# Expert stage: the high and low fp32r halves of the gated hidden activations divided among ScalarE, VectorE and GpSimd

A Trainium2 kernel in raw Bass, reviewed for correctness before it was run.

## The reference

~~~python
import numpy as np
import jax
import jax.numpy as jnp
def _softmax(x, axis=-1):
    return jax.nn.softmax(x, axis=axis)
def _gelu(x):
    return jax.nn.gelu(x, approximate=True)
def _silu(x):
    return jax.nn.silu(x)
def _sigmoid(x):
    return jax.nn.sigmoid(x)
def _layernorm(x, axis=-1, eps=1e-05):
    m = jnp.mean(x, axis=axis, keepdims=True)
    v = jnp.var(x, axis=axis, keepdims=True)
    return (x - m) / jnp.sqrt(v + eps)
def _scatter_add(tgt, idx, src, axis=0):
    return tgt.at[idx].add(src)
def _segment_sum(src, seg, n):
    return jax.ops.segment_sum(src, seg, n)
kernel_name = 'mk_lm_tower_d1_tok_ids256_r4_a0cb89'
def setup_inputs(seed: int=0):
    np.random.seed(seed)
    _w = jnp.asarray
    def _rec_inputs():
        import jax
        import jax.numpy as jnp
        _rk = jax.random.key(seed)
        x = jax.random.randint(jax.random.fold_in(_rk, 1), (8, 512), 0, 64, jnp.int32)
        return x
    x = _rec_inputs()
    def _L0_tok_setup():
        import jax, jax.numpy as jnp
        import numpy as np
        D_MODEL = 128
        N_LAYERS = 4
        VOCAB = 64
        SEQ = 512
        BATCH = 8
        EPS = 1e-05
        def _ln(x, g, b):
            mu = jnp.mean(x, axis=-1, keepdims=True)
            var = jnp.mean(jnp.square(x - mu), axis=-1, keepdims=True)
            return (x - mu) * jax.lax.rsqrt(var + EPS) * g + b
        def _fast_memory(x, mask, W_upd, b_upd, W_f, b_f, decay_param):
            decay = jax.nn.sigmoid(decay_param[0])
            u = jnp.einsum('bsd,de->bse', x, W_upd) + b_upd
            u_t = jnp.swapaxes(u, 0, 1)
            m_t = jnp.swapaxes(mask, 0, 1)[..., None]
            def step(mem, inp):
                u_i, msk = inp
                new = decay * mem + u_i
                mem = msk * new + (1.0 - msk) * mem
                return (mem, mem)
            mem0 = jnp.zeros((x.shape[0], x.shape[2]), x.dtype)
            _, mems = jax.lax.scan(step, mem0, (u_t, m_t))
            mems = jnp.swapaxes(mems, 0, 1)
            return jnp.einsum('bsd,de->bse', mems, W_f) + b_f
        key = jax.random.key(seed)
        ks = jax.random.split(key, 16)
        d, dff = (D_MODEL, 4 * D_MODEL)
        s = 0.02
        inp = {'tokens': jax.random.randint(ks[0], (BATCH, SEQ), 0, VOCAB, dtype=jnp.int64), 'emb': jax.random.normal(ks[1], (VOCAB, d), jnp.float32) * s, 'W_upd': jax.random.normal(ks[2], (d, d), jnp.float32) * s, 'b_upd': jnp.zeros((d,), jnp.float32), 'W_f': jax.random.normal(ks[3], (d, d), jnp.float32) * s, 'b_f': jnp.zeros((d,), jnp.float32), 'decay_param': jnp.zeros((1,), jnp.float32), 'norm_g': jnp.ones((d,), jnp.float32), 'norm_b': jnp.zeros((d,), jnp.float32), 'cms_ln_g': jnp.ones((N_LAYERS, d), jnp.float32), 'cms_ln_b': jnp.zeros((N_LAYERS, d), jnp.float32), 'cms_W1': jax.random.normal(ks[4], (N_LAYERS, d, dff), jnp.float32) * s, 'cms_b1': jnp.zeros((N_LAYERS, dff), jnp.float32), 'cms_W2': jax.random.normal(ks[5], (N_LAYERS, dff, d), jnp.float32) * s, 'cms_b2': jnp.zeros((N_LAYERS, d), jnp.float32), 'head_W': jax.random.normal(ks[6], (d, VOCAB), jnp.float32) * s, 'head_b': jnp.zeros((VOCAB,), jnp.float32)}
        return inp
    _L0_tok_all = _L0_tok_setup()
    _L0_tok_in = {k: v for k, v in _L0_tok_all.items() if k in ('emb', 'W_upd', 'b_upd', 'W_f', 'b_f', 'decay_param', 'norm_g', 'norm_b', 'cms_ln_g', 'cms_ln_b', 'cms_W1', 'cms_b1', 'cms_W2', 'cms_b2', 'head_W', 'head_b')}
    del _L0_tok_all
    def _L0_attn_setup():
        import jax, jax.numpy as jnp
        import numpy as np
        DIM = 64
        HEADS = 4
        DIM_HEAD = 32
        NUM_MEM = 4
        HIDDEN = HEADS * DIM_HEAD
        SCALE = DIM_HEAD ** (-0.5)
        def rmsnorm(x, g):
            n = jnp.linalg.norm(x, axis=-1, keepdims=True)
            return x / jnp.maximum(n, 1e-12) * g * x.shape[-1] ** 0.5
        key = jax.random.key(seed)
        ks = jax.random.split(key, 8)
        B, N = (4, 4096)
        return {'x': jax.random.normal(ks[0], (B, N, DIM), jnp.float32), 't': jax.random.normal(ks[1], (B,), jnp.float32), 'w_qkv': jax.random.normal(ks[2], (DIM, 3 * HIDDEN), jnp.float32) * 0.02, 'mem_kv': jax.random.normal(ks[3], (2, HEADS, DIM_HEAD, NUM_MEM), jnp.float32), 'w_out': jax.random.normal(ks[4], (HIDDEN, DIM), jnp.float32) * 0.02, 'b_out': jnp.zeros((DIM,), jnp.float32), 'g_out': jnp.ones((DIM,), jnp.float32), 'g_pre': jnp.ones((DIM,), jnp.float32)}
    _L0_attn_all = _L0_attn_setup()
    _L0_attn_in = {k: v for k, v in _L0_attn_all.items() if k in ('t', 'w_qkv', 'mem_kv', 'w_out', 'b_out', 'g_out', 'g_pre')}
    del _L0_attn_all
    def _L0_ffn_setup():
        import jax, jax.numpy as jnp
        import numpy as np
        E = 8
        K = 2
        D = 64
        H = 128
        DOUT = 64
        EPS = 1e-05
        key = jax.random.key(seed)
        ks = jax.random.split(key, 9)
        s = 0.02
        return {'x': jax.random.normal(ks[0], (4, 2048, D), jnp.float32), 'gamma': 1.0 + 0.05 * jax.random.normal(ks[1], (D,), jnp.float32), 'beta': 0.05 * jax.random.normal(ks[2], (D,), jnp.float32), 'Wr': 0.01 * jax.random.normal(ks[3], (D, E), jnp.float32), 'br': jnp.zeros((E,), jnp.float32), 'W1': s * jax.random.normal(ks[4], (E, D, H), jnp.float32), 'b1': s * jax.random.normal(ks[5], (E, H), jnp.float32), 'W2': s * jax.random.normal(ks[6], (E, H, DOUT), jnp.float32), 'b2': s * jax.random.normal(ks[7], (E, DOUT), jnp.float32)}
    _L0_ffn_all = _L0_ffn_setup()
    _L0_ffn_in = {k: v for k, v in _L0_ffn_all.items() if k in ('gamma', 'beta', 'Wr', 'br', 'W1', 'b1', 'W2', 'b2')}
    del _L0_ffn_all
    return {'x': x, 'L0_tok_emb': _L0_tok_in['emb'], 'L0_tok_W_upd': _L0_tok_in['W_upd'], 'L0_tok_b_upd': _L0_tok_in['b_upd'], 'L0_tok_W_f': _L0_tok_in['W_f'], 'L0_tok_b_f': _L0_tok_in['b_f'], 'L0_tok_decay_param': _L0_tok_in['decay_param'], 'L0_tok_norm_g': _L0_tok_in['norm_g'], 'L0_tok_norm_b': _L0_tok_in['norm_b'], 'L0_tok_cms_ln_g': _L0_tok_in['cms_ln_g'], 'L0_tok_cms_ln_b': _L0_tok_in['cms_ln_b'], 'L0_tok_cms_W1': _L0_tok_in['cms_W1'], 'L0_tok_cms_b1': _L0_tok_in['cms_b1'], 'L0_tok_cms_W2': _L0_tok_in['cms_W2'], 'L0_tok_cms_b2': _L0_tok_in['cms_b2'], 'L0_tok_head_W': _L0_tok_in['head_W'], 'L0_tok_head_b': _L0_tok_in['head_b'], 'L0_attn_t': _L0_attn_in['t'], 'L0_attn_w_qkv': _L0_attn_in['w_qkv'], 'L0_attn_mem_kv': _L0_attn_in['mem_kv'], 'L0_attn_w_out': _L0_attn_in['w_out'], 'L0_attn_b_out': _L0_attn_in['b_out'], 'L0_attn_g_out': _L0_attn_in['g_out'], 'L0_attn_g_pre': _L0_attn_in['g_pre'], 'L0_ffn_gamma': _L0_ffn_in['gamma'], 'L0_ffn_beta': _L0_ffn_in['beta'], 'L0_ffn_Wr': _L0_ffn_in['Wr'], 'L0_ffn_br': _L0_ffn_in['br'], 'L0_ffn_W1': _L0_ffn_in['W1'], 'L0_ffn_b1': _L0_ffn_in['b1'], 'L0_ffn_W2': _L0_ffn_in['W2'], 'L0_ffn_b2': _L0_ffn_in['b2']}
def reference(x, L0_tok_emb, L0_tok_W_upd, L0_tok_b_upd, L0_tok_W_f, L0_tok_b_f, L0_tok_decay_param, L0_tok_norm_g, L0_tok_norm_b, L0_tok_cms_ln_g, L0_tok_cms_ln_b, L0_tok_cms_W1, L0_tok_cms_b1, L0_tok_cms_W2, L0_tok_cms_b2, L0_tok_head_W, L0_tok_head_b, L0_attn_t, L0_attn_w_qkv, L0_attn_mem_kv, L0_attn_w_out, L0_attn_b_out, L0_attn_g_out, L0_attn_g_pre, L0_ffn_gamma, L0_ffn_beta, L0_ffn_Wr, L0_ffn_br, L0_ffn_W1, L0_ffn_b1, L0_ffn_W2, L0_ffn_b2):
    import jax
    import jax.numpy as jnp
    def _L0_tok_ref(tokens, emb, W_upd, b_upd, W_f, b_f, decay_param, norm_g, norm_b, cms_ln_g, cms_ln_b, cms_W1, cms_b1, cms_W2, cms_b2, head_W, head_b):
        import jax, jax.numpy as jnp
        import numpy as np
        D_MODEL = 128
        N_LAYERS = 4
        VOCAB = 64
        SEQ = 512
        BATCH = 8
        EPS = 1e-05
        def _ln(x, g, b):
            mu = jnp.mean(x, axis=-1, keepdims=True)
            var = jnp.mean(jnp.square(x - mu), axis=-1, keepdims=True)
            return (x - mu) * jax.lax.rsqrt(var + EPS) * g + b
        def _fast_memory(x, mask, W_upd, b_upd, W_f, b_f, decay_param):
            decay = jax.nn.sigmoid(decay_param[0])
            u = jnp.einsum('bsd,de->bse', x, W_upd) + b_upd
            u_t = jnp.swapaxes(u, 0, 1)
            m_t = jnp.swapaxes(mask, 0, 1)[..., None]
            def step(mem, inp):
                u_i, msk = inp
                new = decay * mem + u_i
                mem = msk * new + (1.0 - msk) * mem
                return (mem, mem)
            mem0 = jnp.zeros((x.shape[0], x.shape[2]), x.dtype)
            _, mems = jax.lax.scan(step, mem0, (u_t, m_t))
            mems = jnp.swapaxes(mems, 0, 1)
            return jnp.einsum('bsd,de->bse', mems, W_f) + b_f
        mask = (tokens != 0).astype(emb.dtype)
        x = emb[tokens]
        x = x + _fast_memory(x, mask, W_upd, b_upd, W_f, b_f, decay_param)
        x = _ln(x, norm_g, norm_b)
        for i in range(N_LAYERS):
            h = _ln(x, cms_ln_g[i], cms_ln_b[i])
            h = jax.nn.gelu(jnp.einsum('bsd,df->bsf', h, cms_W1[i]) + cms_b1[i], approximate=False)
            h = jnp.einsum('bsf,fd->bsd', h, cms_W2[i]) + cms_b2[i]
            x = x + h
        return jnp.einsum('bsd,dv->bsv', x, head_W) + head_b
    def _L0_attn_ref(x, t, w_qkv, mem_kv, w_out, b_out, g_out, g_pre):
        import jax, jax.numpy as jnp
        import numpy as np
        DIM = 64
        HEADS = 4
        DIM_HEAD = 32
        NUM_MEM = 4
        HIDDEN = HEADS * DIM_HEAD
        SCALE = DIM_HEAD ** (-0.5)
        def rmsnorm(x, g):
            n = jnp.linalg.norm(x, axis=-1, keepdims=True)
            return x / jnp.maximum(n, 1e-12) * g * x.shape[-1] ** 0.5
        b, n, c = x.shape
        xn = rmsnorm(x, g_pre)
        qkv = xn @ w_qkv
        q, k, v = jnp.split(qkv, 3, axis=-1)
        def to_heads(z):
            return z.reshape(b, n, HEADS, DIM_HEAD).transpose(0, 2, 3, 1)
        q, k, v = map(to_heads, (q, k, v))
        mk = jnp.broadcast_to(mem_kv[0], (b, HEADS, DIM_HEAD, NUM_MEM))
        mv = jnp.broadcast_to(mem_kv[1], (b, HEADS, DIM_HEAD, NUM_MEM))
        k = jnp.concatenate([mk, k], axis=-1)
        v = jnp.concatenate([mv, v], axis=-1)
        q = jax.nn.softmax(q, axis=-2) * SCALE
        k = jax.nn.softmax(k, axis=-1)
        context = jnp.einsum('bhdn,bhen->bhde', k, v)
        out = jnp.einsum('bhde,bhdn->bhen', context, q)
        out = out.transpose(0, 3, 1, 2).reshape(b, n, HIDDEN)
        out = rmsnorm(out @ w_out + b_out, g_out)
        return out + x
    def _L0_ffn_ref(x, gamma, beta, Wr, br, W1, b1, W2, b2):
        import jax, jax.numpy as jnp
        import numpy as np
        E = 8
        K = 2
        D = 64
        H = 128
        DOUT = 64
        EPS = 1e-05
        mu = jnp.mean(x, axis=-1, keepdims=True)
        var = jnp.mean(jnp.square(x - mu), axis=-1, keepdims=True)
        xn = (x - mu) * jax.lax.rsqrt(var + EPS) * gamma + beta
        logits = jnp.einsum('bsd,de->bse', xn, Wr) + br
        top_vals, top_idx = jax.lax.top_k(logits, K)
        w = jax.nn.softmax(top_vals, axis=-1)
        w_full = jnp.einsum('bsk,bske->bse', w, jax.nn.one_hot(top_idx, E, dtype=w.dtype))
        y = jnp.zeros(x.shape[:-1] + (DOUT,), x.dtype)
        for e in range(E):
            h = jax.nn.gelu(jnp.einsum('bsd,dh->bsh', xn, W1[e]) + b1[e], approximate=False)
            y_e = jnp.einsum('bsh,hd->bsd', h, W2[e]) + b2[e]
            y = y + y_e * w_full[..., e, None]
        return y
    h = _L0_tok_ref(x, L0_tok_emb, L0_tok_W_upd, L0_tok_b_upd, L0_tok_W_f, L0_tok_b_f, L0_tok_decay_param, L0_tok_norm_g, L0_tok_norm_b, L0_tok_cms_ln_g, L0_tok_cms_ln_b, L0_tok_cms_W1, L0_tok_cms_b1, L0_tok_cms_W2, L0_tok_cms_b2, L0_tok_head_W, L0_tok_head_b)
    h = h + _L0_attn_ref(_layernorm(h, axis=-1), L0_attn_t, L0_attn_w_qkv, L0_attn_mem_kv, L0_attn_w_out, L0_attn_b_out, L0_attn_g_out, L0_attn_g_pre)
    h = h + _L0_ffn_ref(_layernorm(h, axis=-1), L0_ffn_gamma, L0_ffn_beta, L0_ffn_Wr, L0_ffn_br, L0_ffn_W1, L0_ffn_b1, L0_ffn_W2, L0_ffn_b2)
    return h
_drawn_inputs = setup_inputs
def setup_inputs(seed=0):
    import zlib
    import numpy as np
    out = dict(_drawn_inputs(seed))
    spreads = {'L0_tok_b_upd': (0.0, 0.1),
     'L0_tok_b_f': (0.0, 0.1),
     'L0_tok_norm_g': (1.0, 0.2),
     'L0_tok_norm_b': (0.0, 0.1),
     'L0_tok_cms_ln_g': (1.0, 0.6),
     'L0_tok_cms_ln_b': (0.0, 0.8),
     'L0_tok_cms_b1': (0.0, 0.1),
     'L0_tok_cms_b2': (0.0, 0.1),
     'L0_tok_head_b': (0.0, 0.1),
     'L0_attn_b_out': (0.0, 0.1),
     'L0_attn_g_out': (1.0, 0.2),
     'L0_attn_g_pre': (1.0, 0.6),
     'L0_ffn_br': (0.0, 1.331)}
    factors = {'L0_tok_W_upd': 6.573,
     'L0_attn_mem_kv': 8.0,
     'L0_ffn_gamma': 8.0,
     'L0_ffn_beta': 8.0,
     'L0_ffn_Wr': 4.211,
     'L0_ffn_W1': 5.876,
     'L0_ffn_b1': 8.0,
     'L0_ffn_W2': 5.302,
     'L0_ffn_b2': 20.973}
    for name, (base, spread) in spreads.items():
        noise = np.random.default_rng([zlib.crc32(name.encode()), seed]).standard_normal(out[name].shape)
        drawn = base * np.exp(spread * noise) if base else spread * noise
        out[name] = jnp.asarray(drawn.astype(out[name].dtype))
    for name, factor in factors.items():
        out[name] = (out[name] * factor).astype(out[name].dtype)
    return out
~~~

## The kernel before

This version passed the check below.

Parts that the change does not touch are left out, as marked.

~~~python
import concourse.bass as bass
from concourse import mybir
from contextlib import ExitStack
fp32 = mybir.dt.float32
fp32r = mybir.dt.float32r
i32 = mybir.dt.int32
u32 = mybir.dt.uint32
ALU = mybir.AluOpType
ACT = mybir.ActivationFunctionType
AX = mybir.AxisListType
P = 128
B, S, V = 8, 512, 64
NT = S // P
D, L = 128, 4
F = 4 * D // P
D2 = 64
HEADS, DH, NMEM = 4, 32, 4
E = 8
EPS = 1e-5
FREE = 1
TURN_OWN = 20 + 4 * NT
SKEW = 3
AHEAD = 5
HALF = B // 2
W1_STEP = 6
GATES_BANK = (4, 6, 7, 4, 7, 7, 7, 7)
LOGITS_BANK = (0, 5)
HEAD_BANK = (2, 3, 6, 7)
Z_ROW = 4
W1_BANK = (5, 0, 1, 2)
TOKC = B
C_BUPD, C_BF, C_NG, C_NB = 0, 1, 2, 3
C_LNG, C_LNB, C_B2 = 4, 8, 12
C_B1 = 16
C_GPRE, C_GAMMA, C_BETA = 32, 33, 34
C_EB1 = 35
C_MK = 43
NCOL = 47
R_HEADB, R_BOUT, R_GOUT, R_BR, R_DECAY = 0, 64, 128, 192, 200
NROW = 201
K_ID, K_CEN, K_BLK, K_II, K_BACK8, K_VOC, K_SEL, K_HALF = 0, 128, 256, 384, 448, 456, 457, 465
NCON = 466
class Own:
    def __init__(self, engine, semaphore):
        self.engine, self.semaphore, self.base, self.n = engine, semaphore, 0, 0
    def inc(self, instruction):
        instruction.then_inc(self.semaphore, 1)
        self.n += 1
        return self.base + self.n
    def wait(self, value):
        self.engine.wait_ge(self.semaphore, value)
    def enter(self, i, per_turn, first=0):
        self.start, self.per_turn = self.base + self.n, per_turn
        self.base, self.n = i * per_turn + (self.start - first * per_turn), 0
    def leave(self, turns):
        assert self.n == self.per_turn, (self.n, self.per_turn)
        self.base, self.n = self.start + turns * self.per_turn, 0
def build(nc, tok_in, emb_in, wupd_in, wf_in, w1_in, w2_in, headw_in, cols_in, rows_in, cons_in,
          wqkv_in, wout_in, memv_in, wr_in, ew1_in, ew2_in, eb2_in, out_hbm):
    ctx = ExitStack()
    with ctx:
        def sb(name, shape, dt=fp32):
            return ctx.enter_context(nc.sbuf_tensor(name, shape, dt))
        def sem(name):
            return ctx.enter_context(nc.semaphore(name))
# ... lines 66 to 144 left out
        KEXP = S + NMEM
# ... lines 146 to 162 left out
        R = B * NT
# ... lines 164 to 170 left out
        NSLOT = 4
        hg = hid[:, 0, :, :]
        hw = hid[:, 1, :, :]
        hw_hi = w_cur[:, :, :, :, :].rearrange("p w f h n -> p (w f h n)")
        y_sb = scratch[:, 0:2, :]
        t_sb = tbuf[:, :, :]
        def hw_lo(s):
            return (xn_hi, xn_lo)[s // 2][:, s % 2, :]
        ps = ctx.enter_context(nc.psum_tensor("ps", [P, 8, 512], fp32))
        bank = [ps[:, n, :] for n in range(8)]
        YB, TB, BB = 4, 6, 7
# ... lines 182 to 209 left out
        hhi_ready, hlo_ready, mm2_done = sem("hhi_ready"), sem("hlo_ready"), sem("mm2_done")
        w1_loaded = [sem(f"w1_loaded{f}") for f in range(F)]
        w2_loaded = sem("w2_loaded")
        head_done, h0_ready, mv0_ready = sem("head_done"), sem("h0_ready"), sem("mv0_ready")
        s0_ready = sem("s0_ready")
        z_ready, zhi_ready, zlo_ready = sem("z_ready"), sem("zhi_ready"), sem("zlo_ready")
        res_ready = sem("residual_ready")
        z_t, zt_ready = sem("z_transposed"), sem("zt_ready")
        k_done, qv_done = sem("k_done"), sem("qv_done")
        kmax_ready, kexp_ready, v_ready = sem("kmax_ready"), sem("kexp_ready"), sem("v_ready")
        qsub_ready, qexp_ready, qn_ready = sem("qsub_ready"), sem("qexp_ready"), sem("qn_ready")
        k_t, kt_ready, q_t, qt_ready = sem("k_t"), sem("kt_ready"), sem("q_t"), sem("qt_ready")
        ctx_done, ctm_ready, m_done, m_ready = (sem("ctx_done"), sem("ctm_ready"), sem("m_done"),
                                                sem("m_ready"))
        o_done, o_ready, mvo_ready, r2_ready = (sem("o_done"), sem("o_ready"), sem("mvo_ready"),
                                                sem("r2_ready"))
        h1_ready, mv1_ready, s1_ready = sem("h1_ready"), sem("mv1_ready"), sem("s1_ready")
        ez_ready, ezhi_ready, ezlo_ready = sem("ez_ready"), sem("ezhi_ready"), sem("ezlo_ready")
        ez_t, ezt_ready, eza_ready = sem("ez_t"), sem("ezt_ready"), sem("eza_ready")
        lt_done, lt_copied = sem("lt_done"), sem("lt_copied")
        router_done, gap_ready, gate_tanh = sem("router_done"), sem("gap_ready"), sem("gate_tanh")
        gates_ready, gates_t, gates_copied = sem("gates_ready"), sem("gates_t"), sem("gates_copied")
        pad_zeroed = sem("pad_zeroed")
        e1_done, wb_done, eg_done = sem("e1_done"), sem("wb_done"), sem("eg_done")
        hw_ready, hwhi_ready, hwlo_ready = sem("hw_ready"), sem("hwhi_ready"), sem("hwlo_ready")
        e2_done, y_done, y_copied = sem("e2_done"), sem("y_done"), sem("y_copied")
        yt_done, out_ready = sem("yt_done"), sem("out_ready")
        stored = [sem("stored0"), sem("stored1")]
        def per_tile(ap, width):
            return ap.unsqueeze(2).broadcast_to([P, NT, width])
        def tiles(ap, width=D2):
            return ap.rearrange("p (t c) -> p t c", c=width)
        def at(buf, b):
            return buf[:, bass.ds(b, 1), :].rearrange("p o n -> p (o n)")
        def at_stat(buf, b, c):
            return buf[:, bass.ds(b, 1), :, c].rearrange("p o t -> p (o t)")
        def row64(first):
            return rows[:, first:first + D2].unsqueeze(1).broadcast_to([P, NT, D2])
        def qv_view(k):
            both = ps[:, 4 * k + 2:4 * k + 4, :].rearrange("p a n -> p (a n)")
            return both.rearrange("p (t w c) -> p t w c", t=NT, w=2)
        block = ctx.enter_context(nc.Block())
        @block.sync
        def _(sp):
            def load(name, dst, src):
                sp.dma_start(dst, src).then_inc(ld[name], 16)
            def load_tokens(c):
                piece = slice(c * (B * S // TOKC), (c + 1) * (B * S // TOKC))
                sp.dma_start(toks[:, piece], tok_in[piece].partition_broadcast(P)).then_inc(ld_tok[c], 16)
# ... lines 259 to 280 left out
            for n in (1, L):
# ... lines 282 to 285 left out
                if n == 1:
                    for f in range(F):
                        sp.dma_start(w_cur[:, 0, f, :, :].bitcast(fp32), w_all[:, 0, 0, f, :, :]).then_inc(w1_loaded[f], 16)
                    sp.dma_start(w_cur[:, 1, :, :, :].bitcast(fp32), w_all[:, 0, 1, :, :, :]).then_inc(w2_loaded, 16)
            with sp.Fori(1, L) as l:
                for f in range(F):
                    sp.wait_ge(mm1_done, l * (B * F) + (f + 1 - F))
# ... lines 293 to 295 left out
                sp.dma_start(w_cur[:, 1, :, :, :].bitcast(fp32),
                             w_all[:, bass.ds(l, 1), 1, :, :, :]).then_inc(w2_loaded, 16)
            with sp.Fori(0, B // 2) as g:
                for k in range(2):
                    sp.wait_ge(out_ready, g * 2 + (k + 1) + FREE)
# ... lines 301 to 306 left out
        def _(pool):
# ... lines 308 to 311 left out
            def w2_lo(l):
                pool.wait_ge(w2_hi_ready, l + 1)
                pool.tensor_tensor(w_all[:, l, 1, :, 1, :].bitcast(fp32r),
                                   w2_raw[:, l, :].rearrange("p (f n) -> p f n", f=F),
                                   w_all[:, l, 1, :, 0, :], ALU.subtract).then_inc(w2_lo_ready, 1)
            def inverse_root_of_pair(n):
                pool.wait_ge(stats_ready, n + 2 + FREE)
# ... lines 319 to 331 left out
                pool.tensor_tensor(rstd[:, n % 4:n % 4 + 2, :], vi[:, :, 0, :], twos, ALU.mult).then_inc(rstd_ready, 2)
            def inverse_root_of_row(n, slot):
                pool.wait_ge(stats_ready, n + 1 + FREE)
                st, vi = stats6[:, slot, :, :], var_in[:, slot, :, :]
                own.inc(pool.tensor_tensor(vi[:, 0, :], st[:, :, 1], st[:, :, 4], ALU.subtract))
                v = own.inc(pool.tensor_tensor(vi[:, 1, :], st[:, :, 2], st[:, :, 5], ALU.add))
                own.wait(v)
# ... lines 339 to 345 left out
                own.wait(v)
                pool.tensor_tensor(rstd[:, slot, :], vi[:, 0, :], two[:, 0:NT], ALU.mult).then_inc(rstd_ready, 1)
            pool.wait_ge(mhalf_set, 1)
            inverse_root_of_pair(0)
# ... lines 350 to 357 left out
            for n in range(2):
                inverse_root_of_row(B + n, n % 4)
            with pool.Fori(0, L) as l:
                own.enter(l, B * 6)
                for i in range(B):
# ... lines 363 to 369 left out
            def residual_base(b, k):
# ... lines 371 to 373 left out
                v = own.inc(pool.tensor_tensor(tiles(xc[:, k, :]), tiles(at(h0, b)), per_tile(at_stat(mv0, b, 0), D2),
                                               ALU.subtract))
                own.wait(v)
                v = own.inc(pool.tensor_tensor(tiles(xc[:, k, :]), tiles(xc[:, k, :]),
# ... lines 378 to 391 left out
                own.wait(v)
                pool.tensor_tensor(r2[:, k, :], e2o[:, k, 0, :], mhalf[:, 0:NT], ALU.pow).then_inc(r2_ready, 1)
            def expert_norm(b, k):
                pool.wait_ge(mv1_ready, b + 1)
                alone(pool, "pool")
                v = own.inc(pool.tensor_scalar(t1s[:, k, :], mv1[:, k, :, 1], 1.0 + EPS, EPS * EPS, ALU.mult, ALU.add))
                own.wait(v)
                pool.tensor_tensor(s1[:, k, :], t1s[:, k, :], mhalf[:, 0:NT], ALU.pow).then_inc(s1_ready, 1)
            def pool_turn(g, more):
                for k in range(2):
                    output_norm(g * 2 + k, k)
                for k in range(2):
                    expert_norm(g * 2 + k, k)
                if more:
                    for k in range(2):
                        residual_base(g * 2 + (k + 2), k)
            for k in range(2):
                residual_base(k, k)
            pool.memset(w_pad[:, :, 4 * E:P], 0.0).then_inc(pad_zeroed, 1)
            with pool.Fori(0, B // 2 - 1) as g:
                own.enter(g, 2 * 8)
                pool_turn(g, True)
                own.leave(B // 2 - 1)
            pool_turn(B // 2 - 1, False)
        @block.scalar
        def _(act):
            act.preload_act_table(ACT.Gelu)
            act.wait_ge(ld["rows"], 16)
            act.activation(small[:, 0:1], rows[:, R_DECAY:R_DECAY + 1], ACT.Tanh, scale=0.5).then_inc(tanh_done, 1)
            def decays(n):
                act.wait_ge(decay_done, n + 1)
                if n >= 2:
                    act.wait_ge(scanned, n - 1 + FREE)
                act.activation(scratch[:, 2 + n % 2, :], bank[n % 2], ACT.Copy).then_inc(decay_copied, 1)
            def affine(n):
                act.wait_ge(normed, n + 1 + FREE)
                act.activation(x[:, n, :], x[:, n, :], ACT.Identity, bias=cols[:, C_NB:C_NB + 1],
                               scale=cols[:, C_NG:C_NG + 1]).then_inc(x0_ready, 1)
            def w1_in(l):
                act.activation(scratch[:, 4 + l, :], w1_raw[:, l, :], ACT.Copy,
                               scale=cols[:, C_LNG + l:C_LNG + l + 1]).then_inc(w1_scaled, 1)
            def w2_hi(l):
                act.activation(w_all[:, l, 1, :, 0, :].bitcast(fp32r),
                               w2_raw[:, l, :].rearrange("p (f n) -> p f n", f=F), ACT.Copy).then_inc(w2_hi_ready, 1)
            def w1_hi(l):
                act.wait_ge(w1_centred, l + 1)
                act.activation(w_all[:, l, 0, :, 0, :].bitcast(fp32r),
                               bank[W1_BANK[l]].rearrange("p (f n) -> p f n", f=F),
                               ACT.Copy).then_inc(w1_hi_ready, 1)
            act.wait_ge(ld["cols"], 16)
            for n in range(B + 4):
# ... lines 443 to 447 left out
                if n >= 4:
                    affine(n - 4)
                if n >= W1_STEP + 1 and n - W1_STEP - 1 < L:
                    w1_hi(n - W1_STEP - 1)
                if n >= W1_STEP - 1 and n - W1_STEP + 1 < L:
                    w1_in(n - W1_STEP + 1)
                if n >= 4 and n - 4 < L:
                    w2_hi(n - 4)
            act.wait_ge(folds_ready, 1)
            def xhi(j, i):
                act.wait_ge(normed, j + (B + 1) + FREE)
                act.activation(xn_hi[:, i % 2, :], xn[:, i % 2, :], ACT.Copy).then_inc(xhi_ready, 1)
            xhi(0, 0)
            with act.Fori(0, L) as l:
                for i in range(B):
                    j = l * B + i
                    if i == 0:
                        xhi(j + 1, i + 1)
                    for f in range(F):
# ... lines 467 to 470 left out
                        if f % 2:
                            act.wait_ge(gelu_done, j * F + (f + 1))
                            act.activation(hid_hi[:, i % 2, f - 1:f + 1, :], hid[:, i % 2, f - 1:f + 1, :],
                                           ACT.Copy).then_inc(hhi_ready, 1)
                        if f == 1 and 0 < i < B - 1:
                            xhi(j + 1, i + 1)
                xhi(l * B + B, 0)
            def z_hi(b, k):
                act.wait_ge(z_ready, b + 1)
                act.activation(tiles(zst[:, k, :], 2 * D2)[:, :, 0:D2].bitcast(fp32r), tiles(zf[:, k, :]),
                               ACT.Copy).then_inc(zhi_ready, 1)
            def z_turned(b, k):
                act.wait_ge(z_t, b + 1)
                act.activation(zt[:, k, :], bank[4 * k], ACT.Copy).then_inc(zt_ready, 1)
            def exp_k(b, k):
                act.wait_ge(kmax_ready, b + 1)
# ... lines 487 to 493 left out
            def copy_v(b, k):
                act.wait_ge(qsub_ready, b + 1)
                act.activation(tiles(v_sb[:, k, :], P), qv_view(k)[:, :, 1, :], ACT.Copy).then_inc(v_ready, 1)
            def k_turned(b, k):
                act.wait_ge(k_t, b + 1)
                act.activation(kT[:, k, :], bank[4 * k], ACT.Copy)
                act.activation(memT[0:NMEM, k, :], bank[4 * k + 1][0:NMEM, 0:P], ACT.Copy).then_inc(kt_ready, 1)
            def q_turned(b, k):
                act.wait_ge(q_t, b + 1)
                act.activation(qT[:, k, :], bank[4 * k], ACT.Copy).then_inc(qt_ready, 1)
            def attended(b, k):
                act.wait_ge(o_done, b + 1)
                alone(act, "act")
                act.activation(at(h1, b), bank[4 * k + 1][:, 2 * P:4 * P], ACT.Copy).then_inc(o_ready, 1)
            def ez_hi(b, k):
                act.wait_ge(ez_ready, b + 1)
                alone(act, "act")
                act.activation(tiles(zst1[:, bass.ds(b * S, S)], 2 * D2)[:, :, 0:D2].bitcast(fp32r),
                               tiles(zf[:, k, :]), ACT.Copy).then_inc(ezhi_ready, 1)
            def act_pair(steps, b):
                for step in steps:
                    for k in range(2):
                        step(b + k, k)
            def act_turn(g, more, before):
                now, nxt, prev = g * 2, g * 2 + 2, g * 2 - 2
                if more:
                    act_pair((z_hi,), nxt)
                act_pair((q_turned, attended), now)
                if before:
                    act_pair((ez_hi,), prev)
                if more:
                    act_pair((z_turned, exp_k, k_turned, exp_q, copy_v), nxt)
            act.preload_act_table(ACT.Exp)
# ... lines 527 to 529 left out
            for dst, src, gain in ((wqkv_g[:, :], wqkv_raw[:, :], C_GPRE), (wr_g[:, :], wr_raw[:, :], C_GAMMA),
                                   (ew1_raw[:, :], ew1_raw[:, :], C_GAMMA)):
                act.activation(dst, src, ACT.Copy, scale=cols[:, gain:gain + 1]).then_inc(late_scaled, 1)
            act.activation(ew2[:, :, 0, :], ew2_raw[:, :, :], ACT.Copy)
            act.activation(eb2_hi[:, :], eb2_raw[:, :], ACT.Copy)
            act.wait_ge(late_scaled, 3)
            act.activation(wqkv[:, 0, :], wqkv_g[:, :], ACT.Copy).then_inc(late_hi_ready, 1)
            act.activation(wr[:, 0, :], wr_g[:, :], ACT.Copy)
            act.activation(ew1[:, 0, :], ew1_raw[:, :], ACT.Copy).then_inc(late_hi_ready, 1)
            act_pair((z_hi, z_turned, exp_k, k_turned, exp_q, copy_v), 0)
            act_turn(0, True, False)
            with act.Fori(1, B // 2 - 1) as g:
                act_turn(g, True, True)
            def expert_z_turned(b):
                act.wait_ge(ez_t, b + 1)
                act.activation(z_all[:, b * S:(b + 1) * S], bank[2 + b % 2], ACT.Copy).then_inc(eza_ready, 1)
            def logits_out(b):
                act.wait_ge(lt_done, b + 1)
                if b >= 2:
                    act.wait_ge(router_done, b - 1)
                act.activation(lt_sb[0:2 * E, b % 2, :], bank[6 + b % 2][0:2 * E, :], ACT.Copy).then_inc(lt_copied, 1)
            def gate(half):
                r = slice(half * R // 2, (half + 1) * R // 2)
# ... lines 553 to 564 left out
                logits_out(b)
            act.preload_act_table(ACT.Gelu)
            for step in (expert_z_turned, logits_out):
                for b in (HALF, HALF + 1):
                    step(b)
            gate(0)
            act_pair((ez_hi,), B - 2)
            for step in (expert_z_turned, logits_out):
                for b in (HALF + 2, HALF + 3):
                    step(b)
            def copy_gates(b):
                act.wait_ge(gates_t, b + 1)
                act.activation(wT_all[:, b * S:(b + 1) * S], bank[GATES_BANK[b]],
                               ACT.Copy).then_inc(gates_copied, 1)
            def copy_sum(g, k):
                act.wait_ge(y_done, g * 2 + (k + 1))
                act.activation(y_sb[:, k, :], bank[6 + k], ACT.Copy).then_inc(y_copied, 1)
            def gelu(g, m):
                act.wait_ge(e1_done, g * (2 * E) + (m + 1))
                act.activation(hg[:, m % NSLOT, :], bank[m % 4], ACT.Gelu,
                               bias=eb1_fold[:, m % E:m % E + 1]).then_inc(eg_done, 1)
            def hidden_hi(g, m):
                slot = m % NSLOT
                act.wait_ge(hw_ready, g * (2 * E) + (m + 1))
                act.activation(hw_hi[:, slot * S:(slot + 1) * S], hw[:, slot, :], ACT.Copy).then_inc(hwhi_ready, 1)
            def act_job(g, m, more):
                if m < 2 * E or more:
                    gelu(g, m)
                if m <= 2 * E or more:
                    hidden_hi(g, m - 1)
            def act_experts(g, more):
                for m in range(AHEAD, 2 * E + AHEAD):
                    act_job(g, m, more)
                    if m == E + 4:
                        copy_sum(g, 0)
                    if m == 2 * E + 3:
                        copy_sum(g, 1)
            for b in range(HALF):
                copy_gates(b)
            gate(1)
            for m in range(4):
                gelu(0, m)
            hidden_hi(0, 0)
            gelu(0, 4)
            hidden_hi(0, 1)
            copy_gates(HALF)
            hidden_hi(0, 2)
            copy_gates(HALF + 1)
            hidden_hi(0, 3)
            copy_gates(HALF + 2)
            copy_gates(HALF + 3)
            with act.Fori(0, B // 2 - 1) as g:
                act_experts(g, True)
            act_experts(B // 2 - 1, False)
        @block.vector
        def _(dve):
            own = Own(dve, own_dve)
            for free in (stats_ready, normed, scanned, out_ready):
                dve.sem_inc(free, FREE)
            dve.wait_ge(embt_done, 1)
            dve.tensor_copy(embT, bank[6][:, 0:P]).then_inc(embt_copied, 1)
            dve.wait_ge(ld["cols"], 16)
            dve.wait_ge(u_done, 1)
            v = own.inc(dve.tensor_scalar(uT, bank[7][:, 0:P], cols[:, C_BUPD:C_BUPD + 1], None, ALU.add))
            own.wait(v)
            dve.memset(xn[:, 0, 2 * P:2 * P + 1], 0.0).then_inc(u_ready, 1)
            dve.memset(xn[:, 0, 2 * P + V:2 * P + V + 1], 0.0).then_inc(u_ready, 1)
            dve.wait_ge(tanh_done, 1)
            dve.wait_ge(ld["cons"], 16)
            own.inc(dve.tensor_scalar(small[:, 1:2], small[:, 0:1], 0.5, 0.5, ALU.mult, ALU.add))
            own.inc(dve.tensor_scalar(small[:, 2:3], small[:, 0:1], -0.5, 0.5, ALU.mult, ALU.add))
# ... lines 636 to 654 left out
            own.wait(v)
            dve.tensor_tensor(tab[V:P], tab_full[V:P], tab_hi[V:P].bitcast(fp32), ALU.subtract).then_inc(tables_ready, 1)
            def row_stats(slot, waited):
                dve.wait_ge(x_t, waited)
                for t in range(NT):
                    last = dve.bn_stats(stats6[:, slot, t, :], bank[TB][:, t * P:(t + 1) * P])
                last.then_inc(stats_ready, 1)
            def one_hot(n):
# ... lines 663 to 679 left out
            def w1_lo(l):
                dve.wait_ge(w1_hi_ready, l + 1)
                dve.tensor_tensor(w_all[:, l, 0, :, 1, :].bitcast(fp32r),
                                  bank[W1_BANK[l]].rearrange("p (f n) -> p f n", f=F),
                                  w_all[:, l, 0, :, 0, :], ALU.subtract).then_inc(w1_lo_ready, 1)
            one_hot(0)
            one_hot(1)
# ... lines 687 to 709 left out
            def x_lo(j, i):
                dve.wait_ge(xhi_ready, j + 1)
                dve.tensor_tensor(xn_lo[:, i % 2, :], xn[:, i % 2, :], xn_hi[:, i % 2, :].bitcast(fp32),
                                  ALU.subtract).then_inc(xlo_ready, 1)
            def h_lo(j, i, p):
                dve.wait_ge(hhi_ready, j * 2 + (p + 1))
                dve.tensor_tensor(hid_lo[:, i % 2, 2 * p:2 * p + 2, :], hid[:, i % 2, 2 * p:2 * p + 2, :],
                                  hid_hi[:, i % 2, 2 * p:2 * p + 2, :].bitcast(fp32),
                                  ALU.subtract).then_inc(hlo_ready, 1)
            def residual(j, i, l):
                dve.wait_ge(mm2_done, j + 1)
# ... lines 721 to 758 left out
            def qkv_lo():
                dve.wait_ge(late_hi_ready, 1)
                dve.tensor_tensor(wqkv[:, 1, :], wqkv_g[:, :], wqkv[:, 0, :].bitcast(fp32),
                                  ALU.subtract).then_inc(wqkv_ready, 1)
            def expert_lo():
                dve.wait_ge(late_hi_ready, 2)
# ... lines 765 to 775 left out
                dve.tensor_tensor(ew1[:, 1, :], ew1_raw[:, :], ew1[:, 0, :].bitcast(fp32),
                                  ALU.subtract).then_inc(late_weights, 1)
            def row_moments(src, st, out):
                for t in range(NT):
# ... lines 780 to 795 left out
            def z_lo(b, k):
                dve.wait_ge(zhi_ready, b + 1)
                st = tiles(zst[:, k, :], 2 * D2)
                dve.tensor_tensor(st[:, :, D2:2 * D2].bitcast(fp32r), tiles(zf[:, k, :]), st[:, :, 0:D2],
                                  ALU.subtract).then_inc(zlo_ready, 1)
            def max_k(b, k):
                dve.wait_ge(k_done, b + 1)
# ... lines 803 to 812 left out
            def sub_q(b, k, v):
                own.wait(v)
                dve.tensor_tensor(q_sb[:, k, :].rearrange("p (t h d) -> p t h d", t=NT, h=HEADS), q_heads(k),
                                  qmax[:, k, :].rearrange("p (t h) -> p t h", h=HEADS).unsqueeze(3)
                                  .broadcast_to([P, NT, HEADS, DH]), ALU.subtract).then_inc(qsub_ready, 1)
            def q_by_head(k):
                return q_sb[:, k, :].rearrange("p (a d) -> p a d", d=DH)
# ... lines 820 to 874 left out
            def expert_z_lo(b, k):
# ... lines 876 to 878 left out
                dve.tensor_tensor(st[:, :, D2:2 * D2].bitcast(fp32r), tiles(zf[:, k, :]), st[:, :, 0:D2],
                                  ALU.subtract).then_inc(ezlo_ready, 1)
            def both(step, b):
                for k in range(2):
                    step(b + k, k)
            def both_own(step, b, each=1):
                v = own.base + own.n
                for k in range(2):
                    step(b + k, k, v - each * (1 - k))
            def dve_turn(g, more, before):
                now, nxt, prev = g * 2, g * 2 + 2, g * 2 - 2
                both(sum_q, now)
# ... lines 891 to 945 left out
            dve_turn(0, True, False)
            with dve.Fori(1, B // 2 - 1) as g:
                own.enter(g, TURN_OWN, 1)
                dve_turn(g, True, True)
# ... lines 950 to 953 left out
            def each(ap):
                return ap.unsqueeze(2).broadcast_to([P, R // 2, E])
            def top_two(half):
                r = slice(half * R // 2, (half + 1) * R // 2)
# ... lines 958 to 970 left out
                chain(dve.reduce_max(top[:, 2, r], l, AX.X))
                dve.tensor_tensor(top[:, 4, r], top[:, 0, r], top[:, 2, r], ALU.subtract).then_inc(gap_ready, 1)
                chain(dve.tensor_tensor(e2, l, each(top[:, 2, r]), ALU.is_equal))
                chain(dve.tensor_tensor(e2, e2, later, ALU.mult))
                chain(dve.reduce_max(top[:, 3, r], e2, AX.X))
                own.inc(dve.tensor_tensor(o2, e2, each(top[:, 3, r]), ALU.is_equal))
            def weights(half):
# ... lines 978 to 981 left out
                chain(dve.tensor_scalar(top[:, 7, r], top[:, 5, r], -0.5, 0.5, ALU.mult, ALU.add))
                own.inc(dve.tensor_tensor(o1, o1, each(top[:, 6, r]), ALU.mult))
                chain(dve.tensor_tensor(o2, o2, each(top[:, 7, r]), ALU.mult))
                chain(dve.tensor_tensor(w, o1, o2, ALU.add))
                for c in range(2):
                    w5 = w_pad[:, r, c * 2 * E:(c + 1) * 2 * E]
                    v = own.inc(dve.tensor_copy(w5[:, :, 0:E].bitcast(fp32r), w))
                for c in range(2):
                    w5 = w_pad[:, r, c * 2 * E:(c + 1) * 2 * E]
                    own.wait(v - 1 + c)
                    dve.tensor_tensor(w5[:, :, E:2 * E].bitcast(fp32r), w, w5[:, :, 0:E],
                                      ALU.subtract).then_inc(gates_ready, 1)
            both(expert_centred, B - 2)
            top_two(0)
            both_own(expert_z, B - 2)
            both(expert_z_lo, B - 2)
            weights(0)
            top_two(1)
            weights(1)
            def dve_job(g, m, more):
                n = g * (2 * E) + m
                if m < 2 * E or more:
                    dve.wait_ge(eg_done, n + 1)
                    dve.wait_ge(wb_done, n + 1)
                    dve.tensor_tensor(hw[:, m % NSLOT, :], hg[:, m % NSLOT, :], bank[4 + m % 2],
                                      ALU.mult).then_inc(hw_ready, 1)
                if m >= 1 and (m <= 2 * E or more):
                    slot = (m - 1) % NSLOT
                    dve.wait_ge(hwhi_ready, n)
                    dve.tensor_tensor(hw_lo(slot), hw[:, slot, :], hw_hi[:, slot * S:(slot + 1) * S].bitcast(fp32),
                                      ALU.subtract).then_inc(hwlo_ready, 1)
            def output(g, k):
                b = g * 2 + k
                dve.wait_ge(yt_done, b + 1)
                dve.tensor_tensor(at(h1, b), bank[6 + k][:, 0:NT * D2], at(h1, b), ALU.add).then_inc(out_ready, 1)
            def dve_experts(g, more):
                for m in range(AHEAD, 2 * E + AHEAD):
                    dve_job(g, m, more)
                    if m == E + 4:
                        output(g, 0)
                output(g, 1)
            for m in range(AHEAD):
                dve_job(0, m, True)
            with dve.Fori(0, B // 2 - 1) as g:
                dve_experts(g, True)
            dve_experts(B // 2 - 1, False)
        @block.tensor
        def _(pe):
            def mm(out, lhsT, rhs, start=True, stop=True):
                return pe.matmul(out, lhsT, rhs, start=start, stop=stop)
            pe.wait_ge(ld["cons"], 16)
            pe.wait_ge(ld["emb"], 16)
            pe.transpose(bank[6][:, 0:P], emb2, ident).then_inc(embt_done, 1)
            pe.wait_ge(ld["wupd"], 16)
            pe.wait_ge(embt_copied, 1)
# ... lines 1037 to 1042 left out
            def turn(src, ready, count, n):
# ... lines 1044 to 1047 left out
                last.then_inc(x_t, 1)
            def broadcast(slot, n):
                pe.wait_ge(rstd_ready, n + 1)
                pe.wait_ge(normed, n + FREE)
                for t in range(NT):
                    last = pe.transpose(bank[BB][:, t * P:(t + 1) * P], rstd[:, slot, t:t + 1].broadcast_to([P, P]), ident)
                last.then_inc(rstd_bc, 1)
            def look_up(n):
# ... lines 1056 to 1073 left out
            def centre_w1(l):
# ... lines 1075 to 1077 left out
                elif l == 3:
                    pe.wait_ge(scanned, B - 1 + FREE)
                else:
                    pe.wait_ge(decay_copied, B - 2 + l)
                mm(bank[W1_BANK[l]], centre, scratch[:, 4 + l, :]).then_inc(w1_centred, 1)
# ... lines 1083 to 1269 left out
            for k in range(2):
                k_transposes(k, k)
            with pe.Fori(0, B // 2 - 1) as g:
                pe_turn(g)
            last_turn()
# ... lines 1275 to 1288 left out
                    bias_sum(g, m)
            def hidden(g, m):
                n, e = g * (2 * E) + m, m % E
                z_b = z_all[:, bass.ds(g * (2 * S) + m // E * S, S)]
                if m >= 4:
                    pe.wait_ge(eg_done, n - 3)
                mm(bank[m % 4], ew1[:, 0, e * P:(e + 1) * P], z_b, stop=False)
                mm(bank[m % 4], ew1[:, 1, e * P:(e + 1) * P], z_b, start=False).then_inc(e1_done, 1)
            def spread_gates(g, m):
                n, e = g * (2 * E) + m, m % E
                if m >= 2:
                    pe.wait_ge(hw_ready, n - 1)
                    alone(pe, "pe")
                mm(bank[4 + m % 2], sel[:, e:e + 1].broadcast_to([P, P]),
                   wT_all[:, bass.ds(g * (2 * S) + m // E * S, S)]).then_inc(wb_done, 1)
            def bias_sum(g, m):
                if m:
                    pe.wait_ge(out_ready, g * 2 + (m // E - 1 + FREE))
                    alone(pe, "pe")
                mm(bank[6 + m // E % 2], eb2[:, :], wT_all[:, bass.ds(g * (2 * S) + m // E * S, S)], stop=False)
            def second_products(g, m):
                n = g * (2 * E) + m
                k, e, slot = m // E % 2, m % E, m % NSLOT
                w = ew2[:, e, :, :].rearrange("p h n -> p (h n)")
                pe.wait_ge(hwlo_ready, n + 1)
                mm(bank[6 + k], w, hw_hi[:, slot * S:(slot + 1) * S], start=False, stop=False)
                last = mm(bank[6 + k], w, hw_lo(slot), start=False, stop=e == E - 1)
                if e == E - 1:
                    last.then_inc(y_done, 1)
            def turn_sum(g, k):
                pe.wait_ge(y_copied, g * 2 + (k + 1))
                for t in range(NT):
                    last = mm(bank[6 + k][:, t * D2:(t + 1) * D2], y_sb[:, k, t * P:(t + 1) * P], stack2)
                last.then_inc(yt_done, 1)
            def pe_experts(g, more):
                for m in range(AHEAD, 2 * E + AHEAD):
                    if m == E:
                        pe.wait_ge(gates_copied, B)
                    if m < 2 * E or more:
                        first_products(g, m)
                    if m - SKEW < 2 * E or more:
                        second_products(g, m - SKEW)
                    if m == E + 4:
                        turn_sum(g, 0)
                    if m == 2 * E + 4:
                        turn_sum(g, 1)
            for b in range(HALF):
                turn_gates(b)
            for m in range(4):
# ... lines 1338 to 1352 left out
            turn_gates(HALF + 3)
            with pe.Fori(0, B // 2 - 1) as g:
                pe_experts(g, True)
            pe_experts(B // 2 - 1, False)
def kernel(**inputs):
    import numpy as np
    import concourse.bacc as bacc
    from concourse.bass_utils import run_bass_kernel_spmd
    a = {n: np.asarray(t) for n, t in inputs.items()}
# ... lines 1362 to 1364 left out
    def twice(t):
        return np.concatenate([t, t], axis=0)
    cols = np.concatenate([
        tok["b_upd"][:, None], tok["b_f"][:, None], tok["norm_g"][:, None], tok["norm_b"][:, None],
# ... lines 1369 to 1404 left out
    args = [nc.dram_tensor("in_" + n, t.shape, mybir.dt.from_np(t.dtype), kind="ExternalInput").ap()
            for n, t in arrays.items()]
    out = nc.dram_tensor("out", (B, S, D2), fp32, kind="ExternalOutput").ap()
# ... lines 1408 to 1411 left out
~~~

## The change

In the expert phase each unit's gated hidden tile is split into an fp32r high part and a remainder before the second product. Until now ScalarE made every high part and VectorE every remainder. The change moves load to idle GpSimd: VectorE makes the high part of experts 2 and 6 by repeating the gate multiply with an fp32r output, GpSimd takes the remainders of all experts except 0 and 4, and ScalarE and VectorE keep the rest. ScalarE's high parts, VectorE's remainders and GpSimd's remainders each have their own semaphore, and `units_before` turns a unit number into that producer's count; VectorE's high parts are signalled on `hw_ready`.

~~~diff
--- before.py
+++ after.py
@@ -28,8 +28,14 @@
 HEAD_BANK = (2, 3, 6, 7)
 Z_ROW = 4
 W1_BANK = (5, 0, 1, 2)
 TOKC = B
+HI_BY_DVE = (2, 6)
+LO_BY_DVE = (0, 4)
+def units_before(m, of):
+    return (m // E) * len(of) + sum(e < m % E for e in of)
+HI_BY_ACT = tuple(e for e in range(E) if e not in HI_BY_DVE)
+LO_BY_POOL = tuple(e for e in range(E) if e not in LO_BY_DVE)
 C_BUPD, C_BF, C_NG, C_NB = 0, 1, 2, 3
 C_LNG, C_LNB, C_B2 = 4, 8, 12
 C_B1 = 16
 C_GPRE, C_GAMMA, C_BETA = 32, 33, 34
@@ -230,9 +236,10 @@
         router_done, gap_ready, gate_tanh = sem("router_done"), sem("gap_ready"), sem("gate_tanh")
         gates_ready, gates_t, gates_copied = sem("gates_ready"), sem("gates_t"), sem("gates_copied")
         pad_zeroed = sem("pad_zeroed")
         e1_done, wb_done, eg_done = sem("e1_done"), sem("wb_done"), sem("eg_done")
-        hw_ready, hwhi_ready, hwlo_ready = sem("hw_ready"), sem("hwhi_ready"), sem("hwlo_ready")
+        hw_ready, hwhi_act = sem("hw_ready"), sem("hwhi_act")
+        hwlo_dve, hwlo_pool = sem("hwlo_dve"), sem("hwlo_pool")
         e2_done, y_done, y_copied = sem("e2_done"), sem("y_done"), sem("y_copied")
         yt_done, out_ready = sem("yt_done"), sem("out_ready")
         stored = [sem("stored0"), sem("stored1")]
         def per_tile(ap, width):
@@ -412,8 +419,20 @@
                 own.enter(g, 2 * 8)
                 pool_turn(g, True)
                 own.leave(B // 2 - 1)
             pool_turn(B // 2 - 1, False)
+            def hidden_lo(g, m):
+                e, slot = m % E, m % NSLOT
+                if e in HI_BY_DVE:
+                    pool.wait_ge(hw_ready, g * (2 * E) + (m + 1))
+                else:
+                    pool.wait_ge(hwhi_act, g * (2 * len(HI_BY_ACT)) + units_before(m + 1, HI_BY_ACT))
+                pool.tensor_tensor(hw_lo(slot), hw[:, slot, :], hw_hi[:, slot * S:(slot + 1) * S].bitcast(fp32),
+                                   ALU.subtract).then_inc(hwlo_pool, 1)
+            with pool.Fori(0, B // 2) as g:
+                for m in range(2 * E):
+                    if m % E in LO_BY_POOL:
+                        hidden_lo(g, m)
         @block.scalar
         def _(act):
             act.preload_act_table(ACT.Gelu)
             act.wait_ge(ld["rows"], 16)
@@ -585,13 +604,13 @@
                                bias=eb1_fold[:, m % E:m % E + 1]).then_inc(eg_done, 1)
             def hidden_hi(g, m):
                 slot = m % NSLOT
                 act.wait_ge(hw_ready, g * (2 * E) + (m + 1))
-                act.activation(hw_hi[:, slot * S:(slot + 1) * S], hw[:, slot, :], ACT.Copy).then_inc(hwhi_ready, 1)
+                act.activation(hw_hi[:, slot * S:(slot + 1) * S], hw[:, slot, :], ACT.Copy).then_inc(hwhi_act, 1)
             def act_job(g, m, more):
                 if m < 2 * E or more:
                     gelu(g, m)
-                if m <= 2 * E or more:
+                if (m <= 2 * E or more) and (m - 1) % E in HI_BY_ACT:
                     hidden_hi(g, m - 1)
             def act_experts(g, more):
                 for m in range(AHEAD, 2 * E + AHEAD):
                     act_job(g, m, more)
@@ -607,9 +626,8 @@
             hidden_hi(0, 0)
             gelu(0, 4)
             hidden_hi(0, 1)
             copy_gates(HALF)
-            hidden_hi(0, 2)
             copy_gates(HALF + 1)
             hidden_hi(0, 3)
             copy_gates(HALF + 2)
             copy_gates(HALF + 3)
@@ -1002,15 +1020,19 @@
                 n = g * (2 * E) + m
                 if m < 2 * E or more:
                     dve.wait_ge(eg_done, n + 1)
                     dve.wait_ge(wb_done, n + 1)
-                    dve.tensor_tensor(hw[:, m % NSLOT, :], hg[:, m % NSLOT, :], bank[4 + m % 2],
-                                      ALU.mult).then_inc(hw_ready, 1)
-                if m >= 1 and (m <= 2 * E or more):
+                    slot = m % NSLOT
+                    last = dve.tensor_tensor(hw[:, slot, :], hg[:, slot, :], bank[4 + m % 2], ALU.mult)
+                    if m % E in HI_BY_DVE:
+                        last = dve.tensor_tensor(hw_hi[:, slot * S:(slot + 1) * S], hg[:, slot, :], bank[4 + m % 2],
+                                                 ALU.mult)
+                    last.then_inc(hw_ready, 1)
+                if m >= 1 and (m <= 2 * E or more) and (m - 1) % E in LO_BY_DVE:
                     slot = (m - 1) % NSLOT
-                    dve.wait_ge(hwhi_ready, n)
+                    dve.wait_ge(hwhi_act, g * (2 * len(HI_BY_ACT)) + units_before(m, HI_BY_ACT))
                     dve.tensor_tensor(hw_lo(slot), hw[:, slot, :], hw_hi[:, slot * S:(slot + 1) * S].bitcast(fp32),
-                                      ALU.subtract).then_inc(hwlo_ready, 1)
+                                      ALU.subtract).then_inc(hwlo_dve, 1)
             def output(g, k):
                 b = g * 2 + k
                 dve.wait_ge(yt_done, b + 1)
                 dve.tensor_tensor(at(h1, b), bank[6 + k][:, 0:NT * D2], at(h1, b), ALU.add).then_inc(out_ready, 1)
@@ -1309,9 +1331,12 @@
             def second_products(g, m):
                 n = g * (2 * E) + m
                 k, e, slot = m // E % 2, m % E, m % NSLOT
                 w = ew2[:, e, :, :].rearrange("p h n -> p (h n)")
-                pe.wait_ge(hwlo_ready, n + 1)
+                if e in LO_BY_DVE:
+                    pe.wait_ge(hwlo_dve, g * (2 * len(LO_BY_DVE)) + units_before(m + 1, LO_BY_DVE))
+                else:
+                    pe.wait_ge(hwlo_pool, g * (2 * len(LO_BY_POOL)) + units_before(m + 1, LO_BY_POOL))
                 mm(bank[6 + k], w, hw_hi[:, slot * S:(slot + 1) * S], start=False, stop=False)
                 last = mm(bank[6 + k], w, hw_lo(slot), start=False, stop=e == E - 1)
                 if e == E - 1:
                     last.then_inc(y_done, 1)
~~~

## The check

The check is the build for the chip, then a run in the instruction-level simulator with its race detector on. The run must end, and the outputs must be finite and agree with the reference within bounds. The ways it can end:

A. it passes
B. a data race: two accesses to the same memory (SBUF, PSUM or DRAM) that nothing orders, a PSUM bank conflict among them
C. a semaphore race: a wait that different increments can meet, or an increment or clear that is not ordered with a wait and can change what the wait sees
D. deadlock or hang: instructions wait on each other for ever, whether the build finds the cycle, the simulator stops, or the run times out
E. NaN or inf turns up in an output or on the way
F. wrong values: finite, but they differ from the reference by more than the check allows
G. a read of memory that was never written or still holds another tile's data, or an access out of bounds
H. the build refuses the kernel: no space, an operand or instruction that the hardware rules do not allow, or a check of the builder such as low-precision accumulation
I. the chip stops the program with an error

## The review, before the run

There are 16 units per trip and 4 slots. Because `NSLOT` is 4, slot 0 (e=0,4) gets hi from ScalarE and lo from VectorE. Slot 2 (e=2,6) gets hi from VectorE and lo from GpSimd. Slots 1 and 3 get hi from ScalarE and lo from GpSimd.

**Counts.**
- `hwhi_act` rises 12 per trip. The prologue gives units 0, 1, 3 and the loop gives units 4 to 19 without e=2,6. `units_before(m + 1, HI_BY_ACT)` gives 6 at m=7 and 12 at m=15.
- VectorE waits `units_before(m, HI_BY_ACT)` for unit m-1. At m=17 that is 13, the next trip's unit 0.
- `hwlo_dve` rises 4 per trip and `hwlo_pool` 12. PE runs units 2 to 17 in a trip, and unit 16 waits for 5 on `hwlo_dve`, which is correct.
- GpSimd's `Fori(0, B // 2)` covers all 64 units and does 48 of them. Each semaphore has one incrementing engine, in unit order.

**hw and hw_hi ready for GpSimd.** For e=2,6 GpSimd waits only `hw_ready`. The increment hangs on `last`, the second multiply, and VectorE finishes in order; `row_stats` already relies on this. For the other experts `hwhi_act` implies `hw_ready`.

**VectorE reading its own hw (units 0, 4).** The `hwhi_act` wait passes through ScalarE's wait on `hw_ready`, so the same-engine read is fenced.

**Reuse of hw, hw_hi, hw_lo.** This is the riskiest place, since GpSimd now reads hw and hw_hi while VectorE overwrites hw four units later.
- Multiply m waits `wb_done` n+1. PE issues `spread_gates(m)` after `second_products(m-4)`, run in iteration m-1 with `SKEW = 3`. That product waited for lo(m-4).
- So GpSimd's reads, PE's reads and ScalarE's hi read are finished before VectorE writes. The same chain covers VectorE's early hw_hi write and GpSimd's hw_lo write.
- Unit 4 is the edge, because part of the PE prologue is hidden. Its slot-0 lo(0) remains on VectorE, ahead of multiply 4 and behind `hwhi_act`, as before. Unit 5 follows the whole prologue, which must hold products 0 and 1 because the loop starts at product 2.

**hg reuse.** `gelu(m)` needs multiply m-4. In the loop, where `hidden_hi(m-2)` is dropped, `hidden_hi(m-3)` still ran first and waited for hw_ready ≥ m-2 (trip offset left out), one more than needed. `gelu(6)` follows `hidden_hi(4)`, so both multiplies of unit 2 have read hg.

**PSUM.** The second multiply reads bank 4 + m%2 again. PE rewrites that bank after `hw_ready` ≥ n-1, which now covers both reads. GpSimd's operands are all in SBUF, as the Trainium skill's page "PSUM — Partial Sum Buffer" requires.

**Deadlock.** PE's product m-3 needs GpSimd lo(m-3), which needs at most ScalarE job m-2 and PE's first products of m-2, all earlier. At m=12, `copy_sum` follows `hidden_hi(11)`, which needs only multiply 11, and VectorE's `output` follows multiply 12. At m=19 the hi is skipped and `copy_sum(g, 1)` needs product 15 from PE iteration 18. Dropping `hidden_hi(0, 2)` only releases ScalarE earlier.

**Dtypes and numerics.** A GpSimd subtract into fp32r already exists in `w2_lo`, and a VectorE `tensor_tensor` into fp32r from PSUM in `w1_lo`. VectorE already makes fp32r hi parts for `w_pad`. The high part is the same product rounded once, and lo = hw - hi restores it.

**Build.** `E` is defined above `units_before`. One more semaphore is used in net and no memory. Waits with non-power-of-two factors exist already (`B * 6`, `TURN_OWN`). A register wait before a static GpSimd operation also exists in `inverse_root_of_row`.

**Least trust.** The first writes by new engines into `w_cur` (VectorE, slot 2) and `xn_hi`/`xn_lo` (GpSimd), because possible aliases lie in omitted lines. VectorE at unit 2 has waited `eg_done` 3 and `wb_done` 3, and GpSimd inherits those chains, so earlier users are covered. The omitted body of `alone` leaves a small doubt.

Chances: A 87%, B 5%, C 1%, D 2%, E 0.5%, F 1.5%, G 0.5%, H 2%, I 0.5%.

Forecast: A.

## The result

The version passed the check. It also gave the right result on a Trainium2 chip.

## An earlier try

An earlier version of this change failed with a data race:

~~~text
RaceCondition: Single-core race (core 0)
READ(hid) without proper synchronization with prior op WRITE(hid) which is DVE instruction #810, but this READ is only synchronized with DVE instructions through #809.
Prior Instruction I-2751 : DVE TensorTensor out=[dt.float32@hid_set+3072:[[4096, 128], [1, 512]]] in=[dt.float32@hid_set+1024:[[4096, 128], [1, 512]], dt.float32@ps_set+2048:[[4096, 128], [1, 512]]] op=AluOpType.mult  update:S[hw_ready]++1
Current Instruction I-707 :  PL TensorTensor wait:S[hwhi_dve]>=R[Pool_tmp_704] out=[dt.float32r@xn_lo_set:[[1024, 128], [1, 512]]] in=[dt.float32@hid_set+3072:[[4096, 128], [1, 512]], dt.float32@w_cur_set+1024:[[2048, 128], [1, 512]]] op=AluOpType.subtract  update:S[hwlo_pool]++1
~~~

From that version to this one:

~~~diff
--- before.py
+++ after.py
@@ -231,19 +231,19 @@
                                                 sem("r2_ready"))
         h1_ready, mv1_ready, s1_ready = sem("h1_ready"), sem("mv1_ready"), sem("s1_ready")
         ez_ready, ezhi_ready, ezlo_ready = sem("ez_ready"), sem("ezhi_ready"), sem("ezlo_ready")
         ez_t, ezt_ready, eza_ready = sem("ez_t"), sem("ezt_ready"), sem("eza_ready")
         lt_done, lt_copied = sem("lt_done"), sem("lt_copied")
         router_done, gap_ready, gate_tanh = sem("router_done"), sem("gap_ready"), sem("gate_tanh")
         gates_ready, gates_t, gates_copied = sem("gates_ready"), sem("gates_t"), sem("gates_copied")
         pad_zeroed = sem("pad_zeroed")
         e1_done, wb_done, eg_done = sem("e1_done"), sem("wb_done"), sem("eg_done")
-        hw_ready, hwhi_act, hwhi_dve = sem("hw_ready"), sem("hwhi_act"), sem("hwhi_dve")
+        hw_ready, hwhi_act = sem("hw_ready"), sem("hwhi_act")
         hwlo_dve, hwlo_pool = sem("hwlo_dve"), sem("hwlo_pool")
         e2_done, y_done, y_copied = sem("e2_done"), sem("y_done"), sem("y_copied")
         yt_done, out_ready = sem("yt_done"), sem("out_ready")
         stored = [sem("stored0"), sem("stored1")]
         def per_tile(ap, width):
             return ap.unsqueeze(2).broadcast_to([P, NT, width])
         def tiles(ap, width=D2):
             return ap.rearrange("p (t c) -> p t c", c=width)
         def at(buf, b):
@@ -417,19 +417,19 @@
             pool.memset(w_pad[:, :, 4 * E:P], 0.0).then_inc(pad_zeroed, 1)
             with pool.Fori(0, B // 2 - 1) as g:
                 own.enter(g, 2 * 8)
                 pool_turn(g, True)
                 own.leave(B // 2 - 1)
             pool_turn(B // 2 - 1, False)
             def hidden_lo(g, m):
                 e, slot = m % E, m % NSLOT
                 if e in HI_BY_DVE:
-                    pool.wait_ge(hwhi_dve, g * (2 * len(HI_BY_DVE)) + units_before(m + 1, HI_BY_DVE))
+                    pool.wait_ge(hw_ready, g * (2 * E) + (m + 1))
                 else:
                     pool.wait_ge(hwhi_act, g * (2 * len(HI_BY_ACT)) + units_before(m + 1, HI_BY_ACT))
                 pool.tensor_tensor(hw_lo(slot), hw[:, slot, :], hw_hi[:, slot * S:(slot + 1) * S].bitcast(fp32),
                                    ALU.subtract).then_inc(hwlo_pool, 1)
             with pool.Fori(0, B // 2) as g:
                 for m in range(2 * E):
                     if m % E in LO_BY_POOL:
                         hidden_lo(g, m)
         @block.scalar
@@ -1016,23 +1016,23 @@
             weights(0)
             top_two(1)
             weights(1)
             def dve_job(g, m, more):
                 n = g * (2 * E) + m
                 if m < 2 * E or more:
                     dve.wait_ge(eg_done, n + 1)
                     dve.wait_ge(wb_done, n + 1)
                     slot = m % NSLOT
+                    last = dve.tensor_tensor(hw[:, slot, :], hg[:, slot, :], bank[4 + m % 2], ALU.mult)
                     if m % E in HI_BY_DVE:
-                        dve.tensor_tensor(hw_hi[:, slot * S:(slot + 1) * S], hg[:, slot, :], bank[4 + m % 2],
-                                          ALU.mult).then_inc(hwhi_dve, 1)
-                    dve.tensor_tensor(hw[:, slot, :], hg[:, slot, :], bank[4 + m % 2],
-                                      ALU.mult).then_inc(hw_ready, 1)
+                        last = dve.tensor_tensor(hw_hi[:, slot * S:(slot + 1) * S], hg[:, slot, :], bank[4 + m % 2],
+                                                 ALU.mult)
+                    last.then_inc(hw_ready, 1)
                 if m >= 1 and (m <= 2 * E or more) and (m - 1) % E in LO_BY_DVE:
                     slot = (m - 1) % NSLOT
                     dve.wait_ge(hwhi_act, g * (2 * len(HI_BY_ACT)) + units_before(m, HI_BY_ACT))
                     dve.tensor_tensor(hw_lo(slot), hw[:, slot, :], hw_hi[:, slot * S:(slot + 1) * S].bitcast(fp32),
                                       ALU.subtract).then_inc(hwlo_dve, 1)
             def output(g, k):
                 b = g * 2 + k
                 dve.wait_ge(yt_done, b + 1)
                 dve.tensor_tensor(at(h1, b), bank[6 + k][:, 0:NT * D2], at(h1, b), ALU.add).then_inc(out_ready, 1)
~~~

## Why

**First use of an expert 2 or 6 tile by GpSimd.** Here the order hangs on a single VectorE instruction, and the earlier try shows it. `hidden_lo` reads two tiles, `hw[:, slot, :]` and `hw_hi[...]`, and for these experts VectorE writes both.

In the earlier try VectorE made `hw_hi` first with `.then_inc(hwhi_dve, 1)`. It then made `hw` with `.then_inc(hw_ready, 1)`. GpSimd waited only `hwhi_dve`, so the second write, of `hw`, was covered by nothing.

The tool text names that pair. The address `hid_set+3072` is 2048 + 2·512, which is `hw` slot 2. Expert 2 or 6 falls in slot 2 because `NSLOT` is 4. The read was "only synchronized with DVE instructions through #809", and the write of `hw` is #810.

The passing version writes `hw` first and `hw_hi` second, and ends with `last.then_inc(hw_ready, 1)`. GpSimd waits `pool.wait_ge(hw_ready, g * (2 * E) + (m + 1))`. The kernel relies on one count on the later of VectorE's two instructions covering both. The detector counts the same way, as its "through #809" shows.

**PSUM banks 4 and 5.** The second multiply reads `bank[4 + m % 2]` again. PE refills that bank two units later, behind `pe.wait_ge(hw_ready, n - 1)`. For unit 4 this means a count of 3, reached only after both multiplies of unit 2. Had the increment stayed on the first multiply, PE could have written bank 4 under the second one, and GpSimd could have read `hw_hi` too early (not run).

**Reuse of `hw`, `hw_hi` and `hw_lo` after four units.** In the loop, PE iteration m-1 runs `second_products(g, m - SKEW)`, which is product m-4. It waits `hwlo_pool` or `hwlo_dve`, so the remainder of unit m-4 is done. Only afterwards does PE reach `spread_gates` for unit m, whose `wb_done` VectorE awaits before overwriting the slot. GpSimd's write of `hw_lo` is behind multiply m and so inherits the chain.

**Reuse of `hg`.** `gelu` of unit m overwrites what the one or two multiplies of unit m-4 read. ScalarE skips `hidden_hi` for experts 2 and 6, but the preceding `hidden_hi` waited for a high enough `hw_ready`. In the loop the wait on `e1_done` gives the order too, since PE issues that product after product m-4.

**Counts.**
- ScalarE's high parts are units 0, 1 and 3 before the loop, 12 in each of three trips, and 9 in the last pass. The total is 48.
- GpSimd makes 12 remainders in each of four trips, 48 in all.
- VectorE makes 16 remainders, 4 per group of 16 units.
- `units_before` carries past a trip: m = 17 gives 2·6 + 1 = 13, the first high part of the next trip.
- An extra `hidden_hi(0, 2)` left in the prologue would let every later wait on `hwhi_act` be met one high part early, and a dropped carry would make the waits beyond it too low (not run).

**Numerics.** The high part is the same product stored as fp32r, and the remainder is `hw` minus that stored value. The output agreed with the reference in the simulator and on the chip.

**Not settled.** Only the first-use order is pinned by a failing run. The reuse chains rest on the code and on the detector's silence, and part of the PE prologue is left out. Nothing shown tells whether the division saves time.

## On a chip

The version also gave the right result on a Trainium2 chip, which agrees with the assumption that an increment on VectorE's second multiply also covers the first one's write, though a right result does not prove that order. The page "VectorE: DVE Perf Modes" warns that an unfenced same-engine read after write can be stale, but every read of these tiles here, VectorE's own included, sits behind a semaphore wait. How much VectorE and GpSimd delay each other is shown by no run.

## The review in hindsight

The forecast was right. The deciding step was "The increment hangs on `last`, the second multiply, and VectorE finishes in order": it is the very point on which the earlier try failed, where GpSimd waited on the first of the two writes.

The ranking is open to question. The review called slot reuse "the riskiest place"; PE fences it by running product m-4 in the iteration just before the gate spreading of unit m, a margin of one step, so the concern was fair. The first use has no slack beyond a single VectorE instruction, and it got only two sentences.

The treatment of `hg` was correct. It left out the second chain through `e1_done`, which in the loop would have closed the point without counting skipped high parts.

## What to carry to other kernels

When a consumer reads two tiles that one engine writes with two instructions, check that its wait counts the later instruction and not merely the one whose name matches. The earlier try raced on exactly this, and waiting instead for a single increment on the last write removed the race. When work is split among engines with a semaphore each, recount every producer over prologue, trips and last pass, and check that a repeated read of a PSUM bank also falls before the increment that frees the bank.
